# A change to a kernel

A Trainium2 kernel in raw Bass. Each change is traced through the code before it is run; then its result is given, and at the end why.

## The inputs

From the reference program:

~~~python
kernel_name = 'mk_gnn_preln_d2_gnn_r64_73597c'
_drawn_inputs = setup_inputs
def setup_inputs(seed: int=0):
    np.random.seed(seed)
    _w = jnp.asarray
    def _rec_inputs():
        import jax
        import jax.numpy as jnp
        _gk = jax.random.key(seed)
        x = -0.000202 + 1 * jax.random.normal(jax.random.fold_in(_gk, 1), (100000, 128), jnp.float32)
        src = jax.random.randint(jax.random.fold_in(_gk, 2), (50000,), 0, 100000, jnp.int32)
        dst = jax.random.randint(jax.random.fold_in(_gk, 3), (50000,), 0, 100000, jnp.int32)
        _o = jnp.argsort(dst, stable=True)
        src = src[_o]
        dst = dst[_o]
        edge_type_200 = jax.random.randint(jax.random.fold_in(_gk, 13), (50000,), 0, 200, jnp.int32)
        return (x, src, dst, edge_type_200)
    x, src, dst, edge_type_200 = _rec_inputs()
    def _L0_gnn_setup():
        import jax, jax.numpy as jnp
        import numpy as np
        N = 50000
        E = 500000
        R = 200
        DIN = 128
        DREL = 128
        DOUT = 128
        SLOPE = 0.01
        key = jax.random.key(seed)
        ks = jax.random.split(key, 6)
        x = jax.random.normal(ks[0], (N, DIN), dtype=jnp.float32)
        relation_embedding = jax.random.normal(ks[1], (R, DREL), dtype=jnp.float32)
        edge_index = jax.random.randint(ks[2], (2, E), 0, N, dtype=jnp.int32)
        edge_type = jax.random.randint(ks[3], (E,), 0, R, dtype=jnp.int32)
        W1 = jax.random.normal(ks[4], (2 * DIN + DREL, DOUT), dtype=jnp.float32) * 0.05
        b1 = jnp.zeros((DOUT,), dtype=jnp.float32)
        w2 = jax.random.normal(ks[5], (DOUT,), dtype=jnp.float32) * 0.05
        return {'x': x, 'relation_embedding': relation_embedding, 'W1': W1, 'b1': b1, 'w2': w2, 'edge_index': edge_index, 'edge_type': edge_type}
    _L0_gnn_all = _L0_gnn_setup()
    _L0_gnn_in = {k: v for k, v in _L0_gnn_all.items() if k in ('relation_embedding', 'W1', 'b1', 'w2')}
    del _L0_gnn_all
    def _L1_gnn_setup():
        import jax, jax.numpy as jnp
        import numpy as np
        N_NODES = 100000
        N_EDGES = 25000
        D_FEAT = 128
        key = jax.random.key(seed)
        k1, k2, k3 = jax.random.split(key, 3)
        feats = jax.random.normal(k1, (N_NODES, D_FEAT), dtype=jnp.float32)
        src = jax.random.randint(k2, (N_EDGES,), 0, N_NODES, dtype=jnp.int64)
        dst = jax.random.randint(k3, (N_EDGES,), 0, N_NODES, dtype=jnp.int64)
        return {'feats': feats, 'src': src, 'dst': dst}
    _L1_gnn_all = _L1_gnn_setup()
    _L1_gnn_in = {k: v for k, v in _L1_gnn_all.items() if k in ()}
    del _L1_gnn_all
    return {'x': x, 'src': src, 'dst': dst, 'edge_type_200': edge_type_200, 'L0_gnn_relation_embedding': _L0_gnn_in['relation_embedding'], 'L0_gnn_W1': _L0_gnn_in['W1'], 'L0_gnn_b1': _L0_gnn_in['b1'], 'L0_gnn_w2': _L0_gnn_in['w2']}
def setup_inputs(seed=0):
    import zlib
    import numpy as np
    out = dict(_drawn_inputs(seed))
    spreads = {'L0_gnn_b1': (0.0, 0.1)}
    factors = {'L0_gnn_w2': 6.054}
    for name, (base, spread) in spreads.items():
        noise = np.random.default_rng([zlib.crc32(name.encode()), seed]).standard_normal(out[name].shape)
        drawn = base * np.exp(spread * noise) if base else spread * noise
        out[name] = jnp.asarray(drawn.astype(out[name].dtype))
    for name, factor in factors.items():
        out[name] = (out[name] * factor).astype(out[name].dtype)
    return out
~~~

## The kernel

This version passes the check below. Parts that the changes do not touch are left out, as marked.

~~~python
import concourse.bass as bass
from concourse import mybir
from contextlib import ExitStack
P = 128
D = 128
GS = 16
BG = 4
NBLK = GS // BG
EPS = 1e-5
SLOPE = 0.01
FAR = float(2.0 ** 100)
SKIP = float(2 ** 20)
OFF = 200.0
def wait(engine, semaphore, value):
    if isinstance(value, int) and value <= 0:
        return
    engine.wait_ge(semaphore, value)
class Steps:
    def __init__(self, engine, semaphore, done):
        self.engine, self.semaphore, self.done = engine, semaphore, done
        self.n = 0
    def mark(self, instruction):
        self.n += 1
        instruction.then_inc(self.semaphore, 1)
    def settle(self):
        self.engine.wait_ge(self.semaphore, self.done + self.n)
    def then(self, instruction):
        self.mark(instruction)
        self.settle()
def general_path(nc, ctx, sem, buffers, x, src_e, dst_e, typ_e, out):
    f32, i32, u32 = mybir.dt.float32, mybir.dt.int32, mybir.dt.uint32
    ALU, ACT, AX = mybir.AluOpType, mybir.ActivationFunctionType, mybir.AxisListType.X
    ident, w1a, w1s, ub, relw, R, te_p, c_p, y_p, xe, ae, sel, rows, tiny = buffers
    N, T = x.shape[0], dst_e.shape[1] // P
    NP = -(-N // (GS * P)) * GS * P
    C = D + 1
    full, rest = N // P, N % P
    def table(name, n, m):
        return nc.dram_tensor(name, (n, m), f32, kind="Internal").ap()
    relw_d, c_d = table("relw_d", R, C), table("c_d", T * P, C)
    max_d, sum_d, agg_d, mid_d = table("max_d", NP, 1), table("sum_d", NP, C), table("agg_d", NP, C), table("mid_d", N, D)
    def flat(a, n):
        return a.rearrange("p a b -> p (a b)")[:, 0:n]
    w1b = flat(xe[:, 0, 0:2, :], C)
    cb, gathered, joined, ha = (flat(xe[:, 0, 2 * k:2 * k + 2, :], C) for k in (1, 2, 3, 4))
# ... lines 46 to 57 left out
        def __init__(self, dve, semaphore, turn, per):
            self.dve, self.semaphore, self.base, self.n = dve, semaphore, turn * per, 0
        def then(self, instruction):
            self.n += 1
            instruction.then_inc(self.semaphore, 1)
            self.dve.wait_ge(self.semaphore, self.base + self.n)
    class Roots:
        def __init__(self, name, per):
            self.per = per
            self.var, self.ln, self.root = sem(name + "_var"), sem(name + "_ln"), sem(name + "_root")
        def scalar_turn(self, act, t):
            for k in range(self.per):
                act.wait_ge(self.var, self.per * t + k + 1)
                nc.scalar.activation(log_var, tiny[:, 1, 5:6], ACT.Ln).then_inc(self.ln, 1)
                act.wait_ge(self.ln, self.per * t + k + 1)
                nc.scalar.activation(root0, log_var, ACT.Exp, scale=-0.5).then_inc(self.root, 1)
# ... lines 74 to 90 left out
    NORM = 9
    def tile_of(e, t):
        return e[:, bass.ds(t * P, P)].rearrange("o (p c) -> (o p) c", p=P)
    def rows_of(a, t, n=P):
        return a[bass.ds(t * P, n), :]
    def gather(into, a, at, n, moved):
        nc.gpsimd.indirect_dma_start(out=into, out_offset=None, in_=a,
                                     in_offset=bass.IndirectOffsetOnAxis(ap=at.bitcast(u32), axis=0),
                                     bounds_check=n, oob_is_err=False).then_inc(moved, 16)
    def scatter(a, at, from_, n, moved):
        nc.gpsimd.indirect_dma_start(out=a, out_offset=bass.IndirectOffsetOnAxis(ap=at.bitcast(u32), axis=0), in_=from_,
                                     in_offset=None, bounds_check=n, oob_is_err=False).then_inc(moved, 16)
# ... lines 103 to 105 left out
        def _(dve):
            v.memset(zeros, 0.0)
            v.memset(ones_row, -FAR)
            v.memset(cb, 0.0)
            v.memset(gathered, 0.0)
            v.memset(ha, 1.0)
            for k in range(2):
                v.memset(ae[:, k, :, :], 0.0)
            v.memset(rows[:, 0, :], 0.0)
            v.tensor_copy(w1b[:, 0:D], w1s[:, 1, :])
            v.tensor_copy(w1b[:, D:C], ub[:, :]).then_inc(ready, 1)
        @block.sync
        def _(sp):
            sp.wait_ge(ready, 1)
            sp.dma_start(relw_d[0:P, :], relw[:, 0, :]).then_inc(started, 16)
            sp.dma_start(relw_d[P:R, :], relw[0:R - P, 1, :]).then_inc(started, 16)
            with nc.sync.Fori(0, NP // (GS * P)) as t:
                sp.dma_start(max_d[bass.ds(t * GS * P, GS * P), :].rearrange("(p c) o -> p (c o)", p=P), ones_row[:, 0:GS]
                             ).then_inc(started, 16)
                for half in range(GS):
                    for a in (sum_d, agg_d):
                        sp.dma_start(a[bass.ds(t * GS * P + half * P, P), :], zeros[:, 0:C]).then_inc(started, 16)
            sp.wait_ge(started, 32 + NP // (GS * P) * 16 * (1 + 2 * GS))
    with nc.Block() as block:
        walk, inner, moved = sem("g_messages"), sem("g_messages_dve"), sem("g_messages_moved")
        K, KD = 151, 2 * NORM + 8
        roots = Roots("g_messages", 2)
        @block.sync
        def _(sp):
            sp.sem_inc(walk, 1)
            with nc.sync.Fori(0, T) as t:
                sp.wait_ge(walk, K * t + 1)
                for i, e in ((src_i, src_e), (dst_i, dst_e), (typ_i, typ_e)):
                    sp.dma_start(i, tile_of(e, t)).then_inc(walk, 16)
                sp.wait_ge(walk, K * t + 120)
                sp.dma_start(rows_of(c_d, t), cb).then_inc(walk, 16)
            sp.wait_ge(walk, K * T + 1)
# ... lines 143 to 160 left out
        def _(dve):
            with nc.vector.Fori(0, T) as t:
# ... lines 163 to 174 left out
                chain.then(v.tensor_scalar(other, cb[:, D:C], SLOPE, None, ALU.mult))
                v.tensor_tensor(cb[:, D:C], cb[:, D:C], other, ALU.max).then_inc(walk, 1)
                dve.wait_ge(walk, K * t + 119)
                chain.then(v.tensor_tensor(masked, c_p[:, 1, 0:P], mask, ALU.add))
# ... lines 179 to 183 left out
        def _(pe):
            with nc.tensor.Fori(0, T) as t:
                pe.wait_ge(walk, K * t + 114)
                nc.tensor.transpose(te_p[:, 0, 0:P], h_src, ident[:, :])
                nc.tensor.transpose(te_p[:, 0, P:2 * P], h_dst, ident[:, :])
                nc.tensor.transpose(c_p[:, 0, 0:P], dst_f.to_broadcast([P, P]), ident[:, :]).then_inc(walk, 1)
                pe.wait_ge(walk, K * t + 116)
                nc.tensor.matmul(y_p[:, 0, 0:C], hT[:, 0:P], w1a[:, :], start=True, stop=False)
                nc.tensor.matmul(y_p[:, 0, 0:C], hT[:, P:2 * P], w1b, start=False, stop=True).then_inc(walk, 1)
                pe.wait_ge(walk, K * t + 118)
                nc.tensor.transpose(c_p[:, 1, 0:P], cb[:, D:C].to_broadcast([P, P]), ident[:, :]).then_inc(walk, 1)
        @block.scalar
        def _(act):
            nc.scalar.preload_act_table_set("natural_log_exp_and_others")
            with nc.scalar.Fori(0, T) as t:
                roots.scalar_turn(act, t)
    with nc.Block() as block:
        walk, inner, moved = sem("g_sums"), sem("g_sums_dve"), sem("g_sums_moved")
        KS, KSD = 86, 5
        @block.sync
        def _(sp):
            sp.sem_inc(walk, 1)
            with nc.sync.Fori(0, T) as t:
                sp.wait_ge(walk, KS * t + 1)
                sp.dma_start(dst_i, tile_of(dst_e, t)).then_inc(walk, 16)
                sp.dma_start(cb, rows_of(c_d, t)).then_inc(walk, 16)
            sp.wait_ge(walk, KS * T + 1)
# ... lines 211 to 226 left out
        def _(dve):
            with nc.vector.Fori(0, T) as t:
# ... lines 229 to 237 left out
                dve.wait_ge(walk, KS * t + 70)
                chain.then(v.tensor_tensor(joined, y_p[:, 0, 0:C], gathered, ALU.add))
                assert chain.n == KSD, chain.n
                v.memset(other, 0.0).then_inc(walk, 1)
        @block.scalar
        def _(act):
            nc.scalar.preload_act_table_set("natural_log_exp_and_others")
            with nc.scalar.Fori(0, T) as t:
                act.wait_ge(walk, KS * t + 66)
                nc.scalar.activation(weight, shift, ACT.Exp).then_inc(walk, 1)
        @block.tensor
        def _(pe):
            with nc.tensor.Fori(0, T) as t:
                pe.wait_ge(walk, KS * t + 67)
                nc.tensor.transpose(c_p[:, 0, 0:P], dst_f.to_broadcast([P, P]), ident[:, :]).then_inc(walk, 1)
                pe.wait_ge(walk, KS * t + 69)
                nc.tensor.matmul(y_p[:, 0, 0:C], same, cb, start=True, stop=True).then_inc(walk, 1)
    def dense(name, a, sums, to, per, roots, arithmetic):
        walk, inner = sem(name), sem(name + "_dve")
        with nc.Block() as block:
            @block.sync
            def _(sp):
                def tile(t, n):
                    sp.wait_ge(walk, 49 * t + 1)
                    sp.dma_start(x_src[0:n, :], rows_of(a, t, n)).then_inc(walk, 16)
                    sp.dma_start(gathered[0:n, :], rows_of(sums, t, n)).then_inc(walk, 16)
                    sp.wait_ge(walk, 49 * t + 34)
                    sp.dma_start(rows_of(to, t, n), x_dst[0:n, :]).then_inc(walk, 16)
                sp.sem_inc(walk, 1)
                with nc.sync.Fori(0, full) as t:
                    tile(t, P)
                if rest:
                    tile(full, rest)
                sp.wait_ge(walk, 49 * (full + (rest > 0)) + 1)
            @block.vector
            def _(dve):
                def tile(t):
                    dve.wait_ge(walk, 49 * t + 33)
                    chain = Chain(dve, inner, t, per)
                    arithmetic(chain, roots, t)
                    assert chain.n == per, chain.n
                    v.memset(shift, 0.0).then_inc(walk, 1)
                with nc.vector.Fori(0, full) as t:
                    tile(t)
                if rest:
                    tile(full)
            @block.scalar
            def _(act):
                if roots is None:
                    return
                nc.scalar.preload_act_table_set("natural_log_exp_and_others")
                with nc.scalar.Fori(0, full) as t:
                    roots.scalar_turn(act, t)
                if rest:
                    roots.scalar_turn(act, full)
    def first_layer(chain, roots, t):
        chain.then(v.tensor_scalar(other, gathered[:, D:C], 0.5, None, ALU.max))
        chain.then(v.reciprocal(inverse, other))
        chain.then(v.tensor_scalar(h_src, gathered[:, 0:D], inverse, None, ALU.mult))
        chain.then(v.scalar_tensor_tensor(h_dst, h_src, SLOPE, h_src, ALU.mult, ALU.max))
        chain.then(v.tensor_tensor(x_dst, x_src, h_dst, ALU.add))
    dense("g_first", x, sum_d, mid_d, 5, None, first_layer)
    with nc.Block() as block:
        walk, inner, moved = sem("g_agg"), sem("g_agg_dve"), sem("g_agg_moved")
        KG, KGD = 85, NORM + 3
        roots = Roots("g_agg", 1)
        @block.sync
        def _(sp):
            sp.sem_inc(walk, 1)
            with nc.sync.Fori(0, T) as t:
                sp.wait_ge(walk, KG * t + 1)
                sp.dma_start(src_i, tile_of(src_e, t)).then_inc(walk, 16)
                sp.dma_start(dst_i, tile_of(dst_e, t)).then_inc(walk, 16)
            sp.wait_ge(walk, KG * T + 1)
        @block.gpsimd
        def _(pool):
            last_row = nc.gpsimd.to_reg(N - 1)
            with nc.gpsimd.Fori(0, T) as t:
                pool.wait_ge(walk, KG * t + 33)
                pool.sem_inc(turned, 1)
                gather(x_src, mid_d, src_i, last_row, moved)
                gather(gathered, agg_d, dst_i, last_row, moved)
                pool.wait_ge(moved, 48 * t + 32)
                pool.sem_inc(walk, 32)
# ... lines 322 to 327 left out
        def _(dve):
            with nc.vector.Fori(0, T) as t:
# ... lines 330 to 337 left out
                dve.wait_ge(walk, KG * t + 69)
                chain.then(v.tensor_tensor(joined, y_p[:, 0, 0:C], gathered, ALU.add))
                assert chain.n == KGD, chain.n
                v.memset(shift, 0.0).then_inc(walk, 1)
        @block.tensor
        def _(pe):
            with nc.tensor.Fori(0, T) as t:
                pe.wait_ge(walk, KG * t + 66)
                nc.tensor.transpose(c_p[:, 0, 0:P], dst_f.to_broadcast([P, P]), ident[:, :]).then_inc(walk, 1)
                pe.wait_ge(walk, KG * t + 68)
                nc.tensor.matmul(y_p[:, 0, 0:C], same, ha, start=True, stop=True).then_inc(walk, 1)
        @block.scalar
        def _(act):
            nc.scalar.preload_act_table_set("natural_log_exp_and_others")
            with nc.scalar.Fori(0, T) as t:
                roots.scalar_turn(act, t)
    def second_layer(chain, roots, t):
        norm_relu(chain, h_src, x_src, roots, t, 0)
        chain.then(v.tensor_scalar(other, gathered[:, D:C], 0.5, None, ALU.is_lt))
        chain.then(v.scalar_tensor_tensor(h_dst, h_src, other, gathered[:, 0:D], ALU.mult, ALU.add))
        chain.then(v.tensor_tensor(x_dst, x_src, h_dst, ALU.add))
    dense("g_second", mid_d, agg_d, out, NORM + 3, Roots("g_second", 1), second_layer)
UN = 3
UE = 2
NODES = UN * P
SLOTS = UE * P
QU = 4
XS = 13
XPRE = 5
HALF = 196
NIN = 6
XE = 16
CR = 32
TB = 2
LB = 8
SB_ = 8
LAG = 15
FOREIGN = 400.0
UG = 8
SPANS = ((0, 2), (1, 3), (3, 3), (5, 3), (6, 4), (8, 3), (10, 3), (12, 3), (14, 2))
UT = 5
TT = len(SPANS)
PG = 2 * UG
LB2 = 3
XE2 = 8
XS2 = 14
FIRST = (4, 2)
T_COUNT, T_CHAIN, T_WINDOW, T_APART = 60, 118, 150, 11
class Ring:
    def __init__(self, sem, name, slots, quantum):
        self.sems = [sem(f"{name}{s}") for s in range(slots)]
        self.slots, self.quantum = slots, quantum
    def of(self, n):
        return self.sems[n % self.slots]
    def count(self, n):
        return self.quantum * (n // self.slots + 1)
def gnn_two_layers(nc, x, src_e, dst_e, typ_e, rel, w1, b1, w2, out):
    f32, bf16, i32, u32 = mybir.dt.float32, mybir.dt.bfloat16, mybir.dt.int32, mybir.dt.uint32
    ALU, ACT, AX = mybir.AluOpType, mybir.ActivationFunctionType, mybir.AxisListType.X
    N = x.shape[0]
    W = dst_e.shape[1]
    EC = W // P
    R = rel.shape[0]
    RB = R - P
    RA = P - RB
    RC = 3 * RB - P
    C = D + 1
    NU = -(-N // NODES)
    NQ = -(-NU // QU)
    TC = 3
    TU = -(-NU // TC)
    assert TU * TC == NU and TU <= P and EC == 2 * HALF
    REST = N - (NU - 1) * NODES
    GROUPS = -(-N // P)
    NU2 = -(-GROUPS // UG)
    NP2 = NU2 // 2
    NG2 = NU2 * UG
    assert NU2 <= P and NG2 - 2 == GROUPS and NG2 - 2 == UN * NU - 1
    assert NU - (NQ - 1) * QU == 1 and P < REST < 2 * P
    tab_d = nc.dram_tensor("tab_d", (W, 3), f32, kind="Internal").ap()
    borders_d = nc.dram_tensor("borders_d", (NG2 + PG, 1), f32, kind="Internal").ap()
    scan_d = nc.dram_tensor("scan_d", (NU * UE, 4 * P), f32, kind="Internal").ap()
    place_d = nc.dram_tensor("place_d", (NU, SLOTS), bf16, kind="Internal").ap()
    types_d = nc.dram_tensor("types_d", (NU, SLOTS), bf16, kind="Internal").ap()
    x1_d = nc.dram_tensor("x1_d", (N, D), f32, kind="Internal").ap()
    ctx = ExitStack()
    with ctx:
        def sb(name, shape, dt):
            return ctx.enter_context(nc.sbuf_tensor(name, shape, dt))
        def pb(name, shape, dt):
            return ctx.enter_context(nc.psum_tensor(name, shape, dt))
        def sem(name):
            return ctx.enter_context(nc.semaphore(name))
# ... lines 431 to 456 left out
        pl2, skip2, idf2 = (spare2[0:NP2, k * P:(k + 1) * P] for k in range(3))
        idx_t = sb("idx_t", [P, UE * NU], u32)
        plc_t = sb("plc_t", [P, UE * NU], f32)
        none_t = sb("none_t", [P, UN * NU], f32)
        xn = sb("xn", [P, XS, QU * UN, D], f32)
        xe = sb("xe", [P, XE, UE, D], f32)
        an = sb("an", [P, 2, UN, D], f32)
        ae = sb("ae", [P, 2, UE, D], f32)
# ... lines 465 to 478 left out
        LC = max(LB * (UN + UE), LB2 * (UG + UT + 1))
# ... lines 480 to 507 left out
        x_in = Ring(sem, "x_in", XS2, 32)
        gathered = Ring(sem, "gathered", XE, 16 * UE)
        scratch = xn[:, :, :, :].rearrange("p a b c -> p (a b c)")
        taken = [0]
        def part(n, start=None):
            if start is not None:
                taken[0] = start
            at = taken[0]
            taken[0] += n
            assert taken[0] <= XS * QU * UN * D
            return scratch[:, at:at + n]
        def parts_of(a, q):
            at = q * QU * NODES
            if q < NQ - 1:
                half = QU * UN // 2
                return [(a[at + h * half * P:at + (h + 1) * half * P, :].rearrange("(g p) d -> p g d", p=P),
                         h * half, (h + 1) * half, P) for h in range(2)]
            return [(a[at:at + P, :].rearrange("(g p) d -> p g d", p=P), 0, 1, P),
                    (a[at + P:N, :].rearrange("(g p) d -> p g d", p=REST - P), 1, 2, REST - P)]
        def parts2_of(a, q):
            at = q * UG * P
            if q < NU2 - 1:
                half = UG // 2
                return [(a[at + h * half * P:at + (h + 1) * half * P, :].rearrange("(g p) d -> p g d", p=P),
                         h * half, (h + 1) * half, P) for h in range(2)]
            full = (N - at) // P
            return [(a[at:at + full * P, :].rearrange("(g p) d -> p g d", p=P), 0, full, P),
                    (a[at + full * P:N, :].rearrange("(g p) d -> p g d", p=N - at - full * P), full, full + 1, N - at - full * P)]
# ... lines 536 to 560 left out
        def half(a, e):
            return a[:, :, e * P:(e + 1) * P]
        first_p = s_p[0:TU, 0:2 * P]
        flag_p = s_p[0:1, 2 * P:2 * P + 1]
        def first_sync(sp):
            def first_x(q):
                for rows_, g0, g1, np_ in parts_of(x, q):
                    sp.dma_start(xn[0:np_, q, g0:g1, :], rows_).then_inc(x_in.of(q), 16)
            for to, from_, landed in ((dsti, dst_e, k_dst), (srci, src_e, k_edge), (typi, typ_e, k_edge)):
                sp.dma_start(to, from_.rearrange("o (p c) -> (o p) c", p=P)).then_inc(landed, 16)
# ... lines 571 to 588 left out
        def first_gpsimd(pool):
# ... lines 590 to 617 left out
            for e in range(UE):
                pool.wait_ge(k_idxc, e + 1)
                for u in range(FIRST[e]):
                    j = e * TU + u
                    g.indirect_dma_start(out=xe[:, u, e, :], out_offset=None, in_=x,
                                         in_offset=bass.IndirectOffsetOnAxis(ap=idx_t[:, j:j + 1], axis=0),
                                         bounds_check=last_row, oob_is_err=False).then_inc(gathered.of(u), 16)
        def first_tensor(pe):
            pe.wait_ge(k_const, 1)
# ... lines 627 to 647 left out
        def first_vector(dve):
# ... lines 649 to 659 left out
            steps.then(v.tensor_reduce(cnt1, less1, AX, ALU.add))
            steps.then(v.tensor_scalar(r1, cnt1, 1.0, 0.0, ALU.subtract, ALU.max))
            steps.then(v.tensor_scalar(r2, r1, float(HALF), None, ALU.mult))
            v.tensor_copy(row_at, r2).then_inc(k_row, 1)
# ... lines 664 to 670 left out
            def dot_w2(into, a, n):
                steps.then(v.tensor_tensor_reduce(out=junk[0:n, 0:D], in0=a, in1=w2b[0:n, :], scale=1.0, scalar=0.0,
                                                  op0=ALU.mult, op1=ALU.add, accum_out=into))
# ... lines 674 to 700 left out
            def rows_of(e):
                p, f = pl[:, :, e, 0:P], fo[:, :, e, 0:P]
                v.scalar_tensor_tensor(half(idf, e), f, SKIP, gwin[:, :, e, 0:P, 1], ALU.mult, ALU.add).then_inc(k_idx, 1)
                steps.then(v.scalar_tensor_tensor(half(far, e), f, SKIP, p, ALU.mult, ALU.add))
                v.tensor_scalar(half(pq, e), half(far, e), FOREIGN, None, ALU.min).then_inc(k_plc, 1)
            def tables_of(e):
                dve.wait_ge(k_plc, e + 1)
                v.tensor_copy(half(plb, e), half(pq, e)).then_inc(k_places, 1)
                v.tensor_copy(half(tyb, e), gwin[:, :, e, 0:P, 2]).then_inc(k_types, 1)
# ... lines 710 to 741 left out
        with ExitStack() as ctx2:
            class Layer:
                def __init__(self, n):
                    self.n = n
                    self.ahead = 3 - n
                    self.dve = sem(f"dve_{n}")
                    self.var = sem(f"var_{n}")
                    self.ln = sem(f"ln_{n}")
                    self.rstd0 = sem(f"rstd0_{n}")
                    self.rstd = sem(f"rstd_{n}")
                    self.nrm = sem(f"nrm_{n}")
                    self.sel = sem(f"sel_{n}")
                    self.y = sem(f"y_{n}")
                    self.x1 = sem(f"x1_{n}")
# ... lines 756 to 761 left out
            s_b, s_bT, s_d, s_w, s_sB, s_wT, s_al, s_soft = (sem(name) for name in ("b", "bT", "d", "w", "sB", "wT", "al", "soft"))
            def cut(sizes, most, total=NU):
                at, found = 0, []
                while at < total:
                    n = min(sizes[len(found)] if len(found) < len(sizes) else most, total - at)
                    found.append((at, at + n))
                    at += n
                return found
            def by_unit(batches):
                return {u: j for j, (lo, hi) in enumerate(batches) for u in range(lo, hi)}
            LNB, SMB = cut((2, 2, 4, 4) + 30 * (LB,) + (4, 2, 2, 1), LB), cut((), SB_)
            LN_OF, SM_OF = by_unit(LNB), by_unit(SMB)
            LNB2 = cut((1, 1, 2) + 28 * (LB2,) + (2, 2, 2, 1, 1, 1, 1), LB2, NU2)
            LN2_OF = by_unit(LNB2)
            SM_END = {hi - 1: k for k, (lo, hi) in enumerate(SMB)}
            PAIRS = -(-NU // 2)
            def statistics_steps(batches, ahead):
                units, ends = {}, {}
                done = None
                for j, (lo, hi) in enumerate(batches):
                    end = lo - ahead - (1 if hi == NU2 else 2)
                    if done is None:
                        done = end - (hi - lo)
                    for i, u in enumerate(range(lo, hi)):
                        units.setdefault(min(done + 1 + i * (end - done) // (hi - lo), end), []).append(u)
                    ends[end] = j
                    done = end
                return units, ends
# ... lines 790 to 793 left out
            def column(u, e):
                return (UE * (u // TU) + e) * TU + u % TU
            def xs_of(u):
                return xn[:, u // QU % XS, u % QU * UN:(u % QU + 1) * UN, :]
            def xe_of(u):
                return xe[:, u % XE, :, :]
            def valid(u):
                return 0 <= u < NU
            xgroups = xn[:, :, :, :].rearrange("p a b d -> p (a b) d")
            etiles = xe[:, :, :, :].rearrange("p a b d -> p (a b) d")
            def xs2_of(u):
                at = QU * UN + UG * (u % XS2)
                return xgroups[:, at:at + UG, :]
            def xe2_of(u):
                k = u % XE2
                return etiles[:, UT * k:UT * (k + 1), :] if k < 6 else xgroups[:, UT * (k - 6):UT * (k - 5), :]
            def groups2(u):
                return UG if u < NU2 - 1 else UG - 2
            def tiles2(u):
                return UT - u % 2 if u < NU2 - 1 else TT - UT - 1
            def span_of(u, k):
                first, n = SPANS[k]
                lo, hi = u % 2 * UG, u % 2 * UG + groups2(u)
                return max(first, lo), min(first + n, hi)
            def pieces2(u):
                at, found = 0, []
                for k in range(u % 2 * (UT - 1), u % 2 * UT + tiles2(u)):
                    lo, hi = span_of(u, k)
                    found.append((k, lo, hi, at))
                    at += (hi - lo) * P
                return found
            def landed2(u):
                first_layer = 16 * UE * len(range(u % XE2, NU, XE))
                return first_layer + 16 * ((UT - u % 2) * (u // XE2) + tiles2(u))
            def valid2(u):
                return 0 <= u < NU2
            block = ctx2.enter_context(nc.Block())
            @block.sync
            def _(sp):
                first_sync(sp)
                def load_x(q):
                    if q >= XS:
                        sp.wait_ge(stored.of(q - XS), stored.count(q - XS))
                    for rows_, g0, g1, np_ in parts_of(x, q):
                        sp.dma_start(xn[0:np_, q % XS, g0:g1, :], rows_).then_inc(x_in.of(q), 16)
                def load_x2(q):
                    at, per = UG * P * q, QU * NODES
                    for n in range(at // per, (min(at + UG * P, N) - 1) // per + 1):
                        sp.wait_ge(stored.of(n), stored.count(n))
                    if q < XS2:
                        for n in range(NQ - XS + UG * q // (QU * UN), NQ - XS + (UG * q + UG - 1) // (QU * UN) + 1):
                            sp.wait_ge(stored.of(n), stored.count(n))
                    else:
                        sp.wait_ge(stored.of(NQ + q - XS2), stored.count(NQ + q - XS2))
                    for rows_, g0, g1, np_ in parts2_of(x1_d, q):
                        sp.dma_start(xs2_of(q)[0:np_, g0:g1, :], rows_).then_inc(x_in.of(NQ + q), 16)
                def load_tables(q):
                    wait(sp, s_selT, QU // 2 * (q - TB + 1))
                    wait(sp, s_oh, q - TB + 1)
                    lo, hi = QU * q, min(QU * (q + 1), NU)
                    sp.sem_inc(turns, 1)
                    for to, table in ((plr, place_d), (tyr, types_d)):
                        sp.dma_start(to[:, q % TB, 0:(hi - lo) * SLOTS],
                                     table[lo:hi, :].rearrange("g s -> (g s)").partition_broadcast(P)
                                     ).then_inc(tables_in.of(q), 16)
                def load_scan(k):
                    lo, hi = SMB[k]
                    wait(sp, s_al, k - 1)
                    sp.dma_start(scn[0:UE * (hi - lo), k % 2, :, :].rearrange("g a b -> g (a b)"), scan_d[UE * lo:UE * hi, :]).then_inc(scn_in.of(k), 16)
                def store(q):
                    for i, (rows_, g0, g1, np_) in enumerate(parts_of(x1_d, q)):
                        sp.wait_ge(L1.x1, min(QU // 2 * q + i + 1, PAIRS))
                        sp.dma_start(rows_, xn[0:np_, q % XS, g0:g1, :]).then_inc(stored.of(q), 16)
                def store2(q):
                    sp.wait_ge(L2.x1, q + 1)
                    for rows_, g0, g1, np_ in parts2_of(out, q):
                        sp.dma_start(rows_, xs2_of(q)[0:np_, g0:g1, :]).then_inc(stored.of(NQ + q), 16)
                def load_ends2():
                    by = borders_d.rearrange("(r j) o -> r (j o)", j=PG)
                    last = NP2 - 1
                    sp.dma_start(ends2[0:last, 0:PG], by[0:last, :]).then_inc(k_moved2, 16)
                    sp.dma_start(ends2[0:last, PG:PG + 1], by[1:NP2, 0:1], allow_slow_non_contiguous=True).then_inc(k_moved2, 16)
                    sp.dma_start(ends2[last:NP2, 0:PG - 1], by[last:NP2, 0:PG - 1]).then_inc(k_moved2, 16)
                    for c in (PG - 1, PG):
                        sp.dma_start(ends2[last:NP2, c:c + 1], by[last:NP2, PG - 2:PG - 1]).then_inc(k_moved2, 16)
# ... lines 879 to 895 left out
                for t in range(NQ + behind):
# ... lines 897 to 900 left out
                    elif t + XPRE - NQ < early:
                        load_x2(t + XPRE - NQ)
                    if t % 2 == 0 and 2 <= t // 2 < len(SMB):
                        load_scan(t // 2)
                    if t >= behind:
                        store(t - behind)
                    if t == T_COUNT // QU - 8:
                        sp.dma_start(places1, place_d.rearrange("(k p) s -> p k s", p=TU)).then_inc(k_moved2, 16)
                    if t == T_COUNT // QU + 6:
                        sp.wait_ge(k_borders, 1)
                        sp.dma_start(borders_d[0:UN * NU, :].rearrange("(k p i) o -> p k (i o)", p=TU, i=UN), borders[:, :, :]
                                     ).then_inc(k_moved2, 16)
                    if t == T_COUNT // QU + 10:
                        sp.wait_ge(k_moved2, 32)
                        load_ends2()
                behind = 2
                for t in range(NU2 + behind):
                    if t + early < NU2:
                        load_x2(t + early)
                    if t >= behind:
                        store2(t - behind)
                for n in range(NQ + NU2 - XS2, NQ + NU2):
                    sp.wait_ge(stored.of(n), stored.count(n))
            @block.gpsimd
            def _(pool):
                first_gpsimd(pool)
                last_row = nc.gpsimd.to_reg(N - 1)
                def gather(u):
                    if u == TU:
                        pool.wait_ge(k_idxc, 3)
                    wait(pool, L1.nrm, u - XE + 1)
                    pool.sem_inc(turns, 1)
                    for e in range(UE):
                        if u < FIRST[e]:
                            continue
                        j = column(u, e)
                        nc.gpsimd.indirect_dma_start(out=xe_of(u)[:, e, :], out_offset=None, in_=x,
                                                     in_offset=bass.IndirectOffsetOnAxis(ap=idx_t[:, j:j + 1], axis=0),
                                                     bounds_check=last_row, oob_is_err=False
                                                     ).then_inc(gathered.of(u), 16)
                def gather2(u):
                    wait(pool, L2.nrm, u - XE2 + 1)
                    pool.sem_inc(turns, 1)
                    for k in range(tiles2(u)):
                        j = NP2 * (u % 2 * UT + k) + u // 2
                        nc.gpsimd.indirect_dma_start(out=xe2_of(u)[:, k, :], out_offset=None, in_=x1_d,
                                                     in_offset=bass.IndirectOffsetOnAxis(ap=idx2[:, j:j + 1], axis=0),
                                                     bounds_check=last_row, oob_is_err=False
                                                     ).then_inc(gathered.sems[u % XE2], 16)
                def window2(k):
                    if k == 0:
                        pool.wait_ge(k_borders, 2)
                    else:
                        pool.wait_ge(k_rows2, k)
                    nc.gpsimd.indirect_dma_start(out=win2.rearrange("p c t -> p (c t)"), out_offset=None, in_=tab_d,
                                                 in_offset=bass.IndirectOffsetOnAxis(ap=at2[:, k:k + 1].bitcast(u32), axis=0)
                                                 ).then_inc(k_win2, 16)
                for u in range(NU):
                    k, at = divmod(u - T_WINDOW - 6, T_APART)
                    if at == 0 and 0 <= k < TT:
                        window2(k)
                    gather(u)
                pool.wait_ge(s_c, NU)
                nc.gpsimd.iota(row2, pattern=[[1, 4 * P]], base=0, channel_multiplier=0, allow_small_or_imprecise_dtypes=True
                               ).then_inc(k_row2, 1)
                for n in range(NQ - XS, NQ):
                    pool.wait_ge(stored.of(n), stored.count(n))
                pool.wait_ge(L1.nrm, NU)
                pool.wait_ge(k_tables2, TT)
                for u in range(NU2):
                    gather2(u)
            spare = cs[:, :, :, :].rearrange("p a b c -> p (a b c)")
            WIDE = sum(n for g, n in SPANS) * P // 2
            own2_ = spare[:, 0:3 * UG * D].rearrange("p (u g d) -> p u g d", u=3, d=D)
            edge2 = spare[:, 3 * UG * D:3 * (UG + UT) * D].rearrange("p (u e d) -> p u e d", u=3, d=D)
            sel2 = spare[:, 3 * (UG + UT) * D:3 * (UG + UT) * D + 2 * WIDE].rearrange("p (u s) -> p u s", u=2)
            sums2 = [y_p, c_p, t_p]
            @block.vector
            def _(dve):
                first_vector(dve)
                v = nc.vector
                def rel_parts():
                    for c, n, to in ((0, P, [relk[:, i, :] for i in range(3)]),
                                     (1, RB, [relk[0:RB, 3, :], relx[0:RB, 0, :], relx[0:RB, 1, :]])):
                        sm.then(v.tensor_copy(to[0], relw[0:n, c, :]))
                        sm.then(v.tensor_tensor(junk[0:n, :], relw[0:n, c, :], to[0], ALU.subtract))
                        sm.then(v.tensor_copy(to[1], junk[0:n, :]))
                        last = v.tensor_tensor(to[2], junk[0:n, :], to[1], ALU.subtract)
                        if c == 0:
                            sm.then(last)
                    last.then_inc(k_relx, 1)
                def scan_masks():
                    q = pq.rearrange("p k (e c) -> p (k e) c", c=P)
                    v.memset(mt[:, :, 2, 0:1], 0.0)
                    v.memset(mt[:, :, 3, P - 1:P], 0.0)
                    v.tensor_tensor(mt[:, :, 2, 1:P], q[:, :, 1:P], q[:, :, 0:P - 1], ALU.is_equal)
                    sm.then(v.tensor_tensor(mt[:, :, 3, 0:P - 1], q[:, :, 0:P - 1], q[:, :, 1:P], ALU.is_equal))
                    v.tensor_scalar(mt[:, :, 0:2, :], mt[:, :, 2:4, :], 1.0, FAR, ALU.subtract, ALU.mult).then_inc(k_scan, 1)
                def stats(s):
                    for u in L1.units_at.get(s, ()):
                        j = LN_OF[u]
                        n = u // QU
                        if u % QU == 0:
                            dve.wait_ge(x_in.of(n), x_in.count(n))
                        dve.wait_ge(gathered.of(u), gathered.count(u))
                        at = u - LNB[j][0]
                        if at % 2 == 0:
                            two_rows(j, UN * at, xn[:, n % XS, u % QU * UN:u % QU * UN + 2, :])
                        else:
                            two_rows(j, UN * at - 1, xn[:, n % XS, u % QU * UN - 1:u % QU * UN + 1, :])
                            two_rows(j, UN * at + 1, xn[:, n % XS, u % QU * UN + 1:u % QU * UN + 3, :])
                        if at % 2 == 0 and u == NU - 1:
                            two_rows(j, UN * at + 2, xn[:, n % XS, u % QU * UN + 2:u % QU * UN + 4, :])
                        last = two_rows(j, LB * UN + UE * at, xe_of(u))
                        if u == LNB[j][1] - 1:
                            ln.mark(last)
                def stats2(s):
                    for u in L2.units_at.get(s, ()):
                        j = LN2_OF[u]
                        at = u - LNB2[j][0]
                        dve.wait_ge(x_in.of(NQ + u), x_in.count(NQ + u))
                        for g in range(0, groups2(u), 2):
                            two_rows(j, UG * at + g, xs2_of(u)[:, g:g + 2, :])
                        dve.wait_ge(gathered.sems[u % XE2], landed2(u))
                        c = LB2 * UG + (UT + 1) * at
                        for e in (0, 2):
                            last = two_rows(j, c + e, xe2_of(u)[:, e:e + 2, :])
                        if u % 2 == 0:
                            last = two_rows(j, c + UT - 1, xe2_of(u)[:, 0:UT:UT - 1, :])
                        if u == LNB2[j][1] - 1:
                            ln.mark(last)
                def two_rows(j, c, rows_):
                    return v.bn_stats(st[:, j % 2, c:c + 2, :].rearrange("p c t -> p (c t)"), rows_.rearrange("p r d -> p d r"))
                def variances(L, s):
                    j = L.batch_end.get(s)
                    if j is None:
                        return
                    ln.settle()
                    wait(dve, L.rstd, j)
                    v.tensor_scalar(var[:, :], st[:, j % 2, :, 2], 1.0 / D, EPS, ALU.mult, ALU.add).then_inc(L.var, 1)
                def ln_piece(L, s, piece):
                    j = L.batch_end.get(s - 1)
                    if j is None:
                        return
                    t0, t1 = (tiny[:, c, :] for c in range(2))
                    r = rstd[:, j % 2, :]
                    lo, hi = L.batches[j]
                    if piece == 0:
                        dve.wait_ge(L.rstd0, j + 1)
                        ln.mark(v.tensor_tensor(t0, var[:, :], rstd0[:, :], ALU.mult))
                    if piece == 1:
                        ln.settle()
                        ln.mark(v.scalar_tensor_tensor(t1, t0, -0.5, rstd0[:, :], ALU.mult, ALU.mult))
                    if piece == 2:
# ... lines 1055 to 1057 left out
                        ln.mark(v.scalar_tensor_tensor(r, t1, 1.5, rstd0[:, :], ALU.add, ALU.mult))
                    if piece == 3 and L is L2:
                        ln.settle()
                        k = min(UG * hi, UN * NU) - UG * lo
                        ln.mark(v.tensor_tensor(r[:, 0:k], r[:, 0:k], none_t[:, UG * lo:UG * lo + k], ALU.mult))
                    if piece == 4:
# ... lines 1064 to 1066 left out
                def softmax_piece(s, piece):
# ... lines 1068 to 1074 left out
                    if piece == 0:
                        dve.wait_ge(s_cs, hi)
                        wait(dve, s_bT, k)
                        b = cs[:, lo % CR:lo % CR + hi - lo, :, D]
                        v.scalar_tensor_tensor(sc[:, 0:n].rearrange("p (u e) -> p u e", e=UE), b, SLOPE, b, ALU.mult, ALU.max).then_inc(s_b, 1)
                    if piece == 1:
                        dve.wait_ge(scn_in.of(k), scn_in.count(k))
                        dve.wait_ge(s_bT, k + 1)
                        sm.mark(v.tensor_tensor_scan(mF[0:n, :], reset[:, 0, :], s_p[0:n, 0:P], -FAR, ALU.add, ALU.max))
                    if piece == 2:
                        sm.settle()
                        sm.mark(v.tensor_tensor_scan(mB[0:n, ::-1], reset[:, 1, ::-1], mF[0:n, ::-1], -FAR, ALU.add, ALU.max))
                    if piece == 3:
                        sm.settle()
# ... lines 1089 to 1093 left out
                    if piece == 5:
                        sm.settle()
                        wait(dve, s_wT, k)
                        v.tensor_tensor_scan(sB[0:n, ::-1], reset[:, 3, ::-1], sF[0:n, ::-1], 0.0, ALU.mult, ALU.max).then_inc(s_sB, 1)
                    if piece == 6:
                        dve.wait_ge(s_wT, k + 1)
# ... lines 1100 to 1102 left out
                def places(i):
                    if not 0 <= i < PAIRS:
                        return
                    q, n = 2 * i // QU, min(2, NU - 2 * i)
                    if 2 * i % QU == 0:
                        dve.wait_ge(tables_in.of(q), tables_in.count(q))
                    wait(dve, s_turn, 2 * i - 2)
                    at = 2 * i % QU * SLOTS
# ... lines 1111 to 1115 left out
                def kinds(q):
                    if not 0 <= q < NQ:
                        return
                    dve.wait_ge(tables_in.of(q), tables_in.count(q))
                    wait(dve, s_c, QU * (q - 1))
                    n = min(QU, NU - QU * q) * SLOTS
                    for i in range(3):
                        last = v.tensor_scalar(ot[:, q % 2, i, 0:n], tyr[:, q % TB, 0:n], kcol[:, i:i + 1], None, ALU.is_equal)
                    last.then_inc(s_oh, 1)
# ... lines 1125 to 1137 left out
                def select2(u):
                    if not valid2(u):
                        return
                    wait(dve, L2.y, u - 1)
                    for k, lo, hi, at in pieces2(u):
                        j, n, skip = NP2 * k + u // 2, (hi - lo) * P, (lo - SPANS[k][0]) * P
                        last = v.tensor_scalar(sel2[:, u % 2, at:at + n], row2[:, skip:skip + n], plc2[:, j:j + 1], None, ALU.is_equal)
                    last.then_inc(L2.sel, 1)
# ... lines 1146 to 1218 left out
                def pair_of(i):
                    n = min(2, NU - 2 * i)
                    at = 2 * i % QU * UN
                    return n, xn[:, 2 * i // QU % XS, at:at + n * UN, :]
                def slope1(i):
                    if not 0 <= i < PAIRS:
                        return
                    n, xs = pair_of(i)
                    dve.wait_ge(s_lr, 2 * i + n)
                    at = 2 * i % 4
                    y = lr[:, at:at + n, :, :].rearrange("p u i c -> p (u i) c")[:, :, 0:D]
                    v.scalar_tensor_tensor(y, y, SLOPE, y, ALU.mult, ALU.max).then_inc(s_own, 1)
                def add1(i):
                    if not 0 <= i < PAIRS:
                        return
                    n, xs = pair_of(i)
                    at = 2 * i % 4
                    y = lr[:, at:at + n, :, :].rearrange("p u i c -> p (u i) c")
                    v.tensor_scalar(none_t[:, 2 * UN * i:2 * UN * i + UN * n], y[:, :, D + 1], 0.5, None, ALU.is_lt)
                    dve.wait_ge(s_own, i + 1)
                    v.tensor_tensor(xs, xs, y[:, :, 0:D], ALU.add).then_inc(L1.x1, 1)
                def add2(u):
                    if not valid2(u):
                        return
                    n = groups2(u)
                    dve.wait_ge(L2.y, u + 1)
                    xs = xs2_of(u)[:, 0:n, :].rearrange("p g d -> p (g d)")
                    v.tensor_tensor(xs, xs, sums2[u % 3][:, :, :].rearrange("p b f -> p (b f)")[:, 0:n * D], ALU.add).then_inc(L2.x1, 1)
# ... lines 1247 to 1290 left out
                def roots(L, j):
                    act.wait_ge(L.var, j + 1)
                    a(lnv[:, :], var[:, :], ACT.Ln).then_inc(L.ln, 1)
                    act.wait_ge(L.ln, j + 1)
                    a(rstd0[:, :], lnv[:, :], ACT.Exp, scale=-0.5).then_inc(L.rstd0, 1)
# ... lines 1296 to 1327 left out
                def turned(u):
                    if not valid(u):
                        return
                    act.wait_ge(s_turn, u + 1)
                    wait(act, s_c, u - 1)
                    a(th[:, u % 2, :], t_p[:, u % 2, :], ACT.Copy).then_inc(s_ev, 1)
                def messages(u):
                    if not valid(u):
                        return
                    act.wait_ge(s_c, u + 1)
                    wait(act, L1.y, u - CR + 1)
                    a(cs[:, u % CR, :, 0:C], c_p[:, u % 2, 0:UE * C].rearrange("p (e c) -> p e c", c=C), ACT.Copy).then_inc(s_cs, 1)
                def slopes(u):
                    if not valid(u):
                        return
                    act.wait_ge(L1.y, u + 1)
                    wait(act, L1.x1, (u - 4) // 2 + 1)
                    a(lr[:, u % 4, :, :].rearrange("p i c -> p (i c)"), y_p[:, u % 2, 0:UN * (D + 2)], ACT.Copy).then_inc(s_lr, 1)
                def exponentials(k):
                    n = UE * (SMB[k][1] - SMB[k][0])
                    act.wait_ge(s_d, k + 1)
                    wait(act, s_wT, k)
                    a(soft[0:n, 3, :], soft[0:n, 2, :], ACT.Exp).then_inc(s_w, 1)
# ... lines 1351 to 1428 left out
                def rows_to_tables2(k):
                    pe.wait_ge(k_rows2, k + 1)
                    tr(b_p[:, 0:NP2], pl2, ident[0:NP2, 0:NP2])
                    tr(b_p[:, P:P + NP2], idf2, ident[0:NP2, 0:NP2]).then_inc(k_rows2T, 1)
                def flag2_sum():
                    pe.wait_ge(k_borders, 3)
                    mm(b_p[0:1, 2 * P:2 * P + 1], wrong2[:, TT:TT + 1], ones[0:NP2, :], start=True, stop=True).then_inc(k_flag2, 1)
                def scores_to_rows(k):
                    n = UE * (SMB[k][1] - SMB[k][0])
                    pe.wait_ge(s_b, k + 1)
                    wait(pe, s_d, k)
                    tr(s_p[0:n, 0:P], sc[:, 0:n], ident[:, :]).then_inc(s_bT, 1)
                def weights_to_columns(k):
                    n = UE * (SMB[k][1] - SMB[k][0])
                    pe.wait_ge(s_sB, k + 1)
                    wait(pe, s_al, k)
                    for c, a in enumerate((soft[:, 3, :], soft[:, 5, :])):
                        last = tr(s_p[:, P + n * c:P + n * (c + 1)], a[0:n, :], ident[0:n, 0:n])
                    last.then_inc(s_wT, 1)
# ... lines 1448 to 1466 left out
                def _(sp):
                    sp.wait_ge(k_ready, 1)
                @block.gpsimd
                def _(pool):
                    pool.wait_ge(k_ready, 1)
                @block.vector
                def _(dve):
                    dve.wait_ge(k_ready, 1)
                @block.scalar
                def _(act):
                    act.wait_ge(k_ready, 1)
                @block.tensor
                def _(pe):
                    pe.wait_ge(k_ready, 1)
        with nc.Else(), ExitStack() as ctx3:
            general_path(nc, ctx3, sem, general_buffers, x, src_e, dst_e, typ_e, out)
def kernel(x, src, dst, edge_type_200, L0_gnn_relation_embedding, L0_gnn_W1, L0_gnn_b1, L0_gnn_w2):
# ... lines 1484 to 1489 left out
    def padded(a, end):
        return np.concatenate([a, np.full(width - n_edges, end, a.dtype)]).reshape(1, width)
# ... lines 1492 to 1494 left out
    args = [nc.dram_tensor(f"in_{k}", a.shape, mybir.dt.from_np(a.dtype), kind="ExternalInput").ap() for k, a in arrays.items()]
    out = nc.dram_tensor("out", x.shape, mybir.dt.float32, kind="ExternalOutput").ap()
# ... lines 1497 to 1500 left out
~~~

## The check

Each version is built for the chip and then run in the instruction-level simulator with its race detector on. The run must end, and the outputs must be finite and agree with the reference within bounds. A version can fail by a data race, a semaphore race, a deadlock, NaN or inf, wrong values, a read of memory that it has not written, or a refusal by the build. The simulator fills memory that was never written with NaN and refuses most reads of bytes that still belong to an earlier tile.

## Change 1, to the kernel above

~~~diff
--- before.py
+++ after.py
@@ -382,6 +382,7 @@
 XE2 = 8
 XS2 = 14
 FIRST = (4, 2)
+FLIGHT = 4
 T_COUNT, T_CHAIN, T_WINDOW, T_APART = 60, 118, 150, 11
 class Ring:
     def __init__(self, sem, name, slots, quantum):
@@ -933,15 +934,26 @@
                     for e in range(UE):
                         if u < FIRST[e]:
                             continue
+                        v, at = divmod(UE * u + e - FLIGHT, UE)
+                        if v >= max(FIRST):
+                            pool.wait_ge(gathered.of(v), gathered.count(v) - 16 * (UE - 1 - at))
                         j = column(u, e)
                         nc.gpsimd.indirect_dma_start(out=xe_of(u)[:, e, :], out_offset=None, in_=x,
                                                      in_offset=bass.IndirectOffsetOnAxis(ap=idx_t[:, j:j + 1], axis=0),
                                                      bounds_check=last_row, oob_is_err=False
                                                      ).then_inc(gathered.of(u), 16)
+                order2 = [(u, k) for u in range(NU2) for k in range(tiles2(u))]
+                place2 = {tile: n for n, tile in enumerate(order2)}
+                def in_flight2(u, k):
+                    n = place2[u, k] - FLIGHT
+                    if n >= 0:
+                        v, at = order2[n]
+                        pool.wait_ge(gathered.sems[v % XE2], landed2(v) - 16 * (tiles2(v) - 1 - at))
                 def gather2(u):
                     wait(pool, L2.nrm, u - XE2 + 1)
                     pool.sem_inc(turns, 1)
                     for k in range(tiles2(u)):
+                        in_flight2(u, k)
                         j = NP2 * (u % 2 * UT + k) + u // 2
                         nc.gpsimd.indirect_dma_start(out=xe2_of(u)[:, k, :], out_offset=None, in_=x1_d,
                                                      in_offset=bass.IndirectOffsetOnAxis(ap=idx2[:, j:j + 1], axis=0),
~~~

### Trace

1. The hunks in diff order.
 - Hunk 1 adds the constant `FLIGHT = 4`.
 - Hunk 2a, in `gather(u)` on the gpsimd queue, adds a wait on `gathered.of(v)` before each indirect DMA for which `v >= max(FIRST)`.
 - Hunk 2b adds `order2`, `place2` and `in_flight2`, which wait on `gathered.sems[v % XE2]`.
 - Hunk 2c calls `in_flight2(u, k)` before each gather of `gather2`.
 - No buffer, bank, shape or DMA operand changes. Only waits on the sixteen `gathered` semaphores are new.

2. Names and indices. `v` and `at` are assigned inside `gather` and inside `in_flight2`, so they are local there; the vector block's `v` and the loop's `at` are separate. `tiles2`, `landed2`, `NU2` and `XE2` are defined before the Block. Nothing new is allocated, so there is no space question, and a wait on the Pool queue has no memory operand. This closes.

3. Sizes. N = 100000 and NODES = 384 give NU = 261. GROUPS = 782 and UG = 8 give NU2 = 98. `Ring(sem, "gathered", XE, 16 * UE)` has 16 slots and quantum 32, so `count(n)` is 32 * (n // 16 + 1).

4. Can the first-layer waits deadlock? With UE = 2, `divmod(2*u + e - 4, 2)` gives v = u - 2 and at = e. Units below 4 for e = 0 and below 2 for e = 1 are gathered in `first_gpsimd`, and `gather` skips those. The first wait is at u = 6, e = 0, so v = 4. Both DMAs of unit 4 were issued by `gather(4)`, on slot 4, and nothing else has used that slot. The target is 32 - 16 = 16 for e = 0 and 32 for e = 1, both reachable. At u = 100, v = 98 is on slot 2, count 32 * 7 = 224, with targets 208 and 224; units 2, 18, ..., 82 give 192 beforehand and unit 98 adds 32. At u = 260, v = 258 is on slot 2, with targets 528 and 544. Every awaited DMA comes earlier on the Pool queue, so there is no cycle.

5. Can the second-layer waits deadlock? Even u has 5 tiles, odd u has 4, and u = 97 has 9 - 5 - 1 = 3. The first wait is for (0,4), n = 0, v = 0, at = 0. `landed2(0)` is 32 * 17 + 80 = 624, since units 0, 16, ..., 256 used slot 0, and the target is 624 - 64 = 560. That is 544 plus one DMA. At u = 50, the call (50,0) awaits (49,0), and at u = 97, (97,2) awaits (96,3), each issued four gathers earlier. The targets are reachable.

6. Which increments can meet the first-layer wait at e = 0? The wait at u = 6 is `gathered.of(4) >= 16`. The increments are `.then_inc(gathered.of(u), 16)` from (4,0) and again from (4,1), both on slot 4. When Pool stands at that wait, (4,0), (4,1), (5,0) and (5,1) have all been issued, and no earlier wait makes (4,0) complete before (4,1) is issued. The wait for v = 4 at u = 6 is the first on that slot. Thus 16 can come from (4,0), from (4,1), or from some engines of each.

7. Does the shared Pool queue order those two completions? The Trainium skill's DMA page says descriptors start in order but are pipelined, that nothing orders DMAs across the 16 engines, and that two DMAs in flight on one semaphore can fill each other's count. An intermediate value therefore does not name (4,0). Nothing in the printed lines closes this. The next wait, at e = 1, asks for the full 32 and is unambiguous, but it comes after the ambiguous one.

8. Does the second layer repeat it? Target 560 on slot 0 is awaited with (0,0) through (0,3) all in flight on that slot, so any of four DMAs can supply the 16. Targets 576, 592 and 608 are ambiguous likewise while later tiles of the unit are out; only at = tiles2 - 1 is a full count.

9. Does the ambiguity spoil data? `stats` waits for `gathered.count(u)` and `stats2` for `landed2(u)`, both full totals, and slot reuse is still held by `wait(pool, L1.nrm, u - XE + 1)` and `wait(pool, L2.nrm, u - XE2 + 1)`. The new waits only throttle. Values, memory order and initialisation therefore stay as they were. Lines of `first_gpsimd` are left out, but its printed gathers touch slots 0 to 3 only and do not alter step 6.

10. Weighing: no deadlock, no new data access and no build obstacle appears. The one fault is the partial count on a semaphore shared by concurrent DMAs, first met at u = 6, e = 0 and recurring throughout. The final numbers would probably be right, but a race detector should report that wait as one that different increments can meet. The forecast is a semaphore race; the remaining doubt is whether the detector treats gathers of one queue as completing in order.

Verdict before the run: it fails with a semaphore race (chance of passing: 17 in 100).

### Result

The version failed with a semaphore race.

~~~text
SemaphoreRace: Pool (I-1745) waits for semaphore $165 gathered4 >= 16, which can be met by Pool (I-1738) (incremented it to 16) and also by Pool (I-1739) (incremented it to 32): on hardware the wait may pass after either.
~~~

## Trying a fix

Step 6 found it: in the message, the wait for `gathered4 >= 16` is the one at u = 6, e = 0, and I-1738 and I-1739 are the gathers (4,0) and (4,1). Step 8 names the same slip in `in_flight2`. Each wait must count everything already issued on its semaphore.

~~~diff
--- before.py
+++ after.py
@@ -935,7 +935,7 @@
                         if u < FIRST[e]:
                             continue
-                        v, at = divmod(UE * u + e - FLIGHT, UE)
+                        v = (UE * u + e - FLIGHT) // UE
                         if v >= max(FIRST):
-                            pool.wait_ge(gathered.of(v), gathered.count(v) - 16 * (UE - 1 - at))
+                            pool.wait_ge(gathered.of(v), gathered.count(v))
                         j = column(u, e)
                         nc.gpsimd.indirect_dma_start(out=xe_of(u)[:, e, :], out_offset=None, in_=x,
@@ -948,6 +948,7 @@
                     n = place2[u, k] - FLIGHT
                     if n >= 0:
-                        v, at = order2[n]
-                        pool.wait_ge(gathered.sems[v % XE2], landed2(v) - 16 * (tiles2(v) - 1 - at))
+                        v = order2[n][0]
+                        unissued = tiles2(u) - k if v == u else 0
+                        pool.wait_ge(gathered.sems[v % XE2], landed2(v) - 16 * unissued)
                 def gather2(u):
                     wait(pool, L2.nrm, u - XE2 + 1)
~~~

Unit u - 2 is awaited in full, and its slot is next used after the wait. In the second layer (0,4) awaits 624 - 16 = 608, which is 544 plus all four gathers issued; other waits on an earlier unit ask for its full total. No awaited gather is unissued, so no deadlock appears, and at most four gathers issued by `gather` and `gather2` stay in flight after the starting units. The remaining risk is a fault elsewhere that the first one hid. Chance of passing: 91 in 100.

The patched version passed the check.

The run confirms that counting every increment issued so far removes the ambiguous waits of both layers, though no run tested either hunk alone; the patched version was not run on a chip. It cures the fault but orders more than the change meant to: in the first layer, (u,0) now waits for (u - 2,1) too, and in the second layer, (u,0) waits for all of unit u - 1, and a fifth tile waits for the four before it. The window of `FLIGHT` gathers no longer slides one gather at a time; the bound stays.

## Why change 1 failed

The rule that decides the case: among the increments of DMAs in flight on one semaphore, one that a wait does not count is harmless only when it is ordered after the wait or after the counted increments. The Trainium skill's DMA page gives the reason it fails here: two DMAs in flight on one semaphore can fill each other's count, even from one queue.

Before the change Pool had no wait on a partial count of these semaphores in the printed code. The data was, and still is, guarded by the full totals in `stats` and `stats2` and by the `L1.nrm` and `L2.nrm` waits. On a chip an early pass lets more gathers overlap (not run).

The trace in hindsight. The forecast was right. Steps 6 and 7 decided it and hold.

The result settles step 10's doubt: gathers of one queue are not taken as completing in order. Step 8's second-layer fault, with targets 560 to 608, is not named in the message, which reports only the first-layer wait. The patched version lacks it: a wait on an earlier unit asks for `landed2(v)` in full, and a fifth tile's wait asks for all four gathers that its unit has issued. There 608 stays a target, but only together with (0,4) unissued. Step 9 noted the left-out `first_gpsimd` lines but did not rest on them.

To carry over. When a throttle wait is added on a semaphore that several DMAs in flight increment, check that its target is the sum of all increments issued on it so far; a smaller target can be met by any of them, even from one queue, unless the uncounted ones are ordered after the counted ones.
